# A change to a kernel

A Trainium2 kernel in raw Bass. Each change is traced through the code before it is run; then its result is given, and at the end why.

## The kernel

This version passes the check below. Parts that the changes do not touch are left out, as marked.

~~~python
from contextlib import ExitStack
import concourse.bass as bass
import numpy as np
from concourse import mybir
F32 = mybir.dt.float32
F16 = mybir.dt.float16
BF16 = mybir.dt.bfloat16
ALU = mybir.AluOpType
ACT = mybir.ActivationFunctionType
AX = mybir.AxisListType
B, H, W, DIM = 4, 32, 32, 128
WIN, SHIFT = 8, 4
HEADS, HD = 16, 8
NWIN = (H // WIN) * (W // WIN)
WTOK = WIN * WIN
PAIRS = NWIN * B // 2
TOK = B * H * W
CHUNK = 512
CHUNKS = TOK // CHUNK
TPC = CHUNK // 128
HIDDEN = 4 * DIM
HBLK = HIDDEN // 128
# ... lines 23 to 26 left out
WSCALE = 64.0
MSCALE = 256.0
RSCALE = 1024.0
ROWS = 32
HP = HEADS // 2
MAXROW = 3 * HD
def at(start, size):
    return bass.ds(start, size)
def build(nc, t):
    ctx = ExitStack()
    with ctx:
        def sb(name, shape, dt=F32):
            return ctx.enter_context(nc.sbuf_tensor(name, shape, dt))
        def sem(name):
            return ctx.enter_context(nc.semaphore(name))
# ... lines 42 to 44 left out
        gains = sb("gains", [128, 4])
        w_scaled = sb("w_scaled", [128, 2 * HIDDEN])
# ... lines 47 to 51 left out
        ident = sb("ident", [128, 128])
        ident16 = sb("ident16", [128, 128], F16)
# ... lines 54 to 56 left out
        proj_w16 = sb("proj_w16", [128, 2, DIM], F16)
        proj_b = sb("proj_b", [128, DIM])
        fc1_w = sb("fc1_w", [128, 2 * HIDDEN])
        fc1_w16 = sb("fc1_w16", [128, 2, 2 * HIDDEN], F16)
        fc1_b = sb("fc1_b", [128, 2 * HBLK])
        fc1_bias = sb("fc1_bias", [128, 2 * HBLK])
        fc2_w = sb("fc2_w", [128, HBLK, DIM])
        fc2_ws = sb("fc2_ws", [128, HBLK, DIM])
        cols = sb("cols", [128, 4])
        fg_w = sb("fg_w", [128, 2, 64])
        fg_b = sb("fg_b", [64, 4])
# ... lines 68 to 80 stand in the diff
        q_rows = until_mlp.enter_context(nc.sbuf_tensor("q_rows", [128, 2, HEADS, ROWS], F16))
        k_rows = until_mlp.enter_context(nc.sbuf_tensor("k_rows", [128, 2, HEADS, ROWS], F16))
        k_t = until_mlp.enter_context(nc.sbuf_tensor("k_t", [128, 2, 4, 4, 128], F16))
        ps = ctx.enter_context(nc.psum_tensor("ps", [128, 8, 512], F32))
# ... lines 85 to 88 left out
        rest_loaded = sem("rest_loaded")
        x_loaded = [sem(f"x_loaded{c}") for c in range(CHUNKS)]
# ... lines 91 to 100 left out
        proj_w_lo = sem("proj_w_lo")
# ... lines 102 to 107 left out
        fc1_b_sum = sem("fc1_b_sum")
        fc1_b_ready = sem("fc1_b_ready")
        fc1_w_scaled = sem("fc1_w_scaled")
        fc1_w_hi = sem("fc1_w_hi")
        fc1_w_lo = sem("fc1_w_lo")
        fc2_w_ready = sem("fc2_w_ready")
# ... lines 114 to 144 left out
        rec_done = sem("rec_done")
        norm_done = sem("norm_done")
        def wait(eng, s, value):
# ... lines 148 to 153 stand in the diff
            stats = tmp("stats", [128, CHUNKS, TPC, 6])
            mv = tmp("mv", [128, CHUNKS, TPC, 2])
            veps = tmp("veps", [128, CHUNKS, TPC])
            rstd = tmp("rstd", [128, CHUNKS, TPC])
            nmean = tmp("nmean", [128, CHUNKS, TPC])
            nmr = tmp("nmr", [128, CHUNKS, TPC])
# ... lines 160 to 167 left out
            q_t = tmp("q_t", [128, 2, 4, 128], F16)
            q_t2 = tmp("q_t2", [128, 2, 4, 128], F16)
            mx = tmp("mx", [128, 2, HEADS])
            e_buf = tmp("e_buf", [128, 2, HEADS, WTOK])
# ... lines 172 to 178 stand in the diff
            t2_ps = ps[:, T2_BANK, 0:256].bitcast(F16).rearrange("p (c q) -> p c q", c=4)
            pv_ps = ps[:, PV_BANK, 0:HP * 4 * (HD + 1)].rearrange("p (h e r d) -> p h e r d", h=HP, e=2, r=2)
            FIRST, LAST = -2, PAIRS + 2
            LOOP_FROM, LOOP_TO = 4, PAIRS - 2
            EARLY = 3
            def nothing(c):
                pass
            def peeled(body, norm, low, turn, numbers):
                for n in numbers:
# ... lines 188 to 191 left out
                    if c < CHUNKS:
                        turn(c)
                    if c + 1 < CHUNKS:
# ... lines 195 to 210 stand in the diff
                for j in groups:
                    rows = slice(ROWS * j, ROWS * j + ROWS)
                    last = copy(k_t[rows, u, j], t1_ps[rows, 1])
                return last
            ATTN = ((sel33, "sel33"), (rope, "rope"), (identb, "identb"), (proj_w, "proj_w"))
            REST = ((fc1_w, "fc1_w"), (fc1_b, "fc1_b"), (fc2_w, "fc2_w"), (ident, "ident"), (proj_b, "proj_b"),
                    (cols, "cols"), (fg_w, "fg_w"), (fg_b, "fg_b"), (wv, "wv"), (ones, "ones"))
            @block.sync
            def _(sp):
                for c in range(CHUNKS):
                    sp.dma_start(x_all[:, TPC * c:TPC * c + TPC, :],
                                 t["x"][:, TPC * c:TPC * c + TPC, :]).then_inc(x_loaded[c], 16)
                for dst, name in REST:
                    sp.dma_start(dst[:], t[name]).then_inc(rest_loaded, 16)
            @block.tensor
            def _(pe):
                def ln_turn(c):
# ... lines 228 to 264 left out
                def turn(out, rows):
# ... lines 266 to 269 left out
                def body(n, it, u, parts):
# ... lines 271 to 275 left out
                    if valid(n, -2):
                        wait(pe, rope_done, n + 2)
                        pe.wait_ge(ln_ready, (n + 2) // TPC + 1 if isinstance(n, int) and n < LOOP_FROM else CHUNKS)
                        project(qkv_ps[:, 0:2 * DIM], n + 2, slice(0, 2 * DIM)).then_inc(qk_done, 1)
                    if valid(n, 0):
# ... lines 281 to 283 left out
                        scores(S_BANK, queries(q_t, u), keys(u), it, 0, parts).then_inc(s_done, 1)
                    if valid(n, 1):
                        wait(pe, q2_ready, n)
                        wait(pe, exp_done, n - 1)
                        scores(ST_BANK, keys(v), queries(q_t2, v), it if u else it - 1, 1, parts).then_inc(st_done, 1)
                    if valid(n, -1):
                        wait(pe, lo_done, n + 2)
                        wait(pe, kd_ready, n + 1)
                        wait(pe, ka_ready, n + 1)
                        turn(t1_ps[:, 0], q_rows[:, v])
                        turn(t1_ps[:, 1], k_rows[:, v]).then_inc(t1_done, 1)
                    if isinstance(n, int) and n == PAIRS + 1:
                        pe.wait_ge(rest_loaded, 16 * len(REST))
                        for k in range(2 * HBLK):
                            last = pe.matmul(qkv_ps[:, k:k + 1], fc1_w[:, 128 * k:128 * k + 128], g1b1[:, 3:4],
                                             start=True, stop=True)
                        last.then_inc(fc1_b_sum, 1)
                    if valid(n, 3):
                        wait(pe, plo_done, n - 2)
                        wait(pe, norm_done, n - 3)
                        pe.wait_ge(ln_ready, CHUNKS)
# ... lines 305 to 311 left out
                    if valid(n, 1):
                        wait(pe, vlo_done, n - 1)
                        wait(pe, q2_ready, n)
                        project(v_ps, n - 1, slice(2 * DIM, 3 * DIM)).then_inc(v_done, 1)
                    if valid(n, 0):
                        wait(pe, mlo_done, n + 1)
                        wait(pe, q2_ready, n)
                        turn(t2_ps, q_rows[:, u]).then_inc(t2_done, 1)
                first_steps(pe, lambda n, it, u: body(n, it, u, 1), turn=ln_turn)
                pe.wait_ge(mask_hi, 1)
                pe.wait_ge(mask_known, 1)
# ... lines 323 to 331 stand in the diff
                    dve.memset(rows[:].bitcast(F32), 0.0).then_inc(rows_set, 1)
                dve.wait_ge(rows_set, 3)
                dve.memset(k_rows[:, :, :, MAXROW:MAXROW + 2], MSCALE).then_inc(rows_set, 1)
# ... lines 335 to 355 left out
                dve.tensor_scalar(gains[:], g1b1[:], WSCALE, None, ALU.mult).then_inc(gains_ready, 1)
# ... lines 357 to 381 left out
                def body(n, it, u):
# ... lines 383 to 391 left out
                    if valid(n, 0):
# ... lines 393 to 400 left out
                        dve.scalar_tensor_tensor(out=lo, in0=mx[:, u, :], scalar=-1.0 / MSCALE, in1=hi,
                                                 op0=ALU.mult, op1=ALU.subtract).then_inc(mlo_done, 1)
                    if valid(n, 2):
                        dve.wait_ge(vhi_done, n - 1)
                        for e in range(2):
                            rows = slice(64 * e, 64 * e + 64)
# ... lines 407 to 414 left out
                    if valid(n, 3):
                        i = n - 3
                        dve.wait_ge(pv_done, n - 2)
                        for r in range(2):
                            rows = slice(64 * r, 64 * r + 64)
# ... lines 420 to 422 left out
                        for r in range(2):
                            rows = slice(64 * r, 64 * r + 64)
                            last = dve.tensor_tensor(
                                a_all[rows, at(i, 1)].rearrange("p a e h d -> p h (a e) d"),
# ... lines 427 to 433 stand in the diff
                    act.dma_start(dst[:], t[name]).then_inc(const_loaded, 16)
                for dst, name in ((g1b1, "g1b1"), (qkv_w, "qkv_w"), (qkv_b, "qkv_b")):
                    act.dma_start(dst[:], t[name]).then_inc(qkv_loaded, 16)
                act.dma_start(mask_f[:], t["mask"]).then_inc(mask_loaded, 16)
# ... lines 438 to 441 left out
                def ln_hi_of(c):
# ... lines 443 to 447 left out
                def ln_turned_of(c):
                    act.wait_ge(ln_turned, c + 1)
                    copy(xn_all[:, TPC * c:TPC * c + TPC].rearrange("p t s q -> p (t s q)"),
                         ps[:, PV_BANK, :].bitcast(F16)).then_inc(ln_ready, 1)
# ... lines 452 to 474 left out
                def body(n, it, u):
# ... lines 476 to 487 left out
                    if valid(n, 1):
                        act.wait_ge(v_done, n)
                        wait(act, pv_done, n - 2)
                        for e in range(2):
                            rows = slice(64 * e, 64 * e + 64)
# ... lines 493 to 495 left out
                    if valid(n, -2):
# ... lines 497 to 499 left out
                        copy(k_rows[:, u].rearrange("p h (r d) -> p h r d", d=HD)[:, :, 0:3:2, :],
                             rot[:, u, 1].unsqueeze(2).broadcast_to([128, HEADS, 2, HD])).then_inc(hi_done, 1)
                    if valid(n, 1):
# ... lines 503 to 509 stand in the diff
                                                   (v_hi[0:64, :, :, 0, :, HD:HD + 1], WSCALE),
                                                   (v_hi[64:128, :, :, 1, :, HD:HD + 1], WSCALE))):
                    if k >= 1:
                        pool.wait_ge(v_set, k)
                    pool.memset(part, value).then_inc(v_set, 1)
                pool.wait_ge(v_set, 4)
                pool.wait_ge(const_loaded, 32)
                def ln_rstd_of(c):
                    pool.wait_ge(ln_stats, 2 * c + 2)
                    pool.tensor_tensor(veps[:, c, :], mv[:, c, :, 1], ln_const[:, 1, :], ALU.add).then_inc(ln_pool, 1)
                    pool.tensor_tensor(nmean[:, c, :], mv[:, c, :, 0], ln_const[:, 2, :], ALU.mult).then_inc(ln_pool, 1)
                    pool.wait_ge(ln_pool, 3 * c + 2)
                    pool.tensor_tensor(rstd[:, c, :], veps[:, c, :], ln_const[:, 0, :], ALU.pow).then_inc(ln_pool, 1)
                    pool.wait_ge(ln_pool, 3 * c + 3)
                    pool.tensor_tensor(nmr[:, c, :], nmean[:, c, :], rstd[:, c, :], ALU.mult).then_inc(ln_rstd, 1)
                def ln_lo_of(c):
# ... lines 526 to 541 left out
                def norm(c):
# ... lines 543 to 548 left out
                    if c + 1 == CHUNKS:
                        pool.wait_ge(proj_w_hi, 1)
                        pool.tensor_tensor(proj_w16[:, 1, :], proj_ws[:], proj_w16[:, 0, :], ALU.subtract)\
                            .then_inc(proj_w_lo, 1)
# ... lines 553 to 560 left out
                def body(n, it, u):
                    v = 1 - u
                    if valid(n, -1):
                        pool.wait_ge(hi_done, n + 2)
                        pool.tensor_tensor(q_rows[:, v, :, 16:24], rot[:, v, 0], q_rows[:, v, :, 0:8], ALU.subtract)
                        pool.memset(q_rows[:, v, :, MAXROW:MAXROW + 2], 0.0)
                        pool.tensor_tensor(k_rows[:, v, :, 8:16], rot[:, v, 1], k_rows[:, v, :, 0:8], ALU.subtract)\
                            .then_inc(lo_done, 1)
                    if valid(n, -2):
                        pool.wait_ge(rope_done, n + 3)
                        wait(pool, hi_done, n + 1)
                        pool.tensor_tensor(
                            rot[:, u].rearrange("p a h (s d) -> p (a h) s d", s=2),
                            ta[:, u].rearrange("p a h (s d) -> p (a h) s d", s=2),
                            tb[:, u].rearrange("p a h (s d) -> p (a h) s d", s=2)[:, :, ::-1, :], ALU.add)\
                            .then_inc(r_done, 1)
# ... lines 577 to 855 stand in the diff
        fg_ready = sem("fg_ready")
        v4_done = sem("v4_done")
        v4_ready = sem("v4_ready")
# ... lines 859 to 876 left out
        with ExitStack() as st:
            def tmp(name, shape, dt=F32):
                return st.enter_context(nc.sbuf_tensor(name, shape, dt))
# ... lines 880 to 899 left out
            def steps(eng, body):
                for b in range(-1, B):
                    body(b, b // 2, b % 2, b >= 0, b + 1 < B)
# ... lines 903 to 1066 left out
            def _(sp):
                for u in range(2):
                    sp.sem_inc(stored[u], 32)
                def body(b, half, u, cur, nxt):
                    if cur:
                        for k in range(2):
                            sp.wait_ge(o_ready, b * 2 + k + 1)
                            sp.dma_start(t["out"][at(b, 1), :, 512 * k:512 * k + 512].rearrange("a p n -> (a p) n"),
                                         ob[:, u, 512 * k:512 * k + 512]).then_inc(stored[u], 16)
                steps(sp, body)
                for u in range(2):
                    sp.wait_ge(stored[u], 32 * (B // 2 + 1))
# ... lines 1079 to 1083 left out
    rows = np.broadcast_to(ang[:, None, :], (WIN, WIN, d1)).reshape(WTOK, d1)
    cols = np.broadcast_to(ang[None, :, :], (WIN, WIN, d1)).reshape(WTOK, d1)
# ... lines 1086 to 1110 left out
    fc1_b = L0("fc1_b").reshape(2 * HBLK, 128).T
# ... lines 1112 to 1133 left out
        "fg_w": np.stack([np.tile(L1("Wq"), (1, 4)), np.tile(L1("Wk"), (1, 4))], 1),
        "fg_b": np.stack([np.tile(L1("bq"), 4), np.tile(L1("bk"), 4), lo_f, lo_g], 1),
# ... lines 1136 to 1150 left out
~~~

## The check

Each version is built for the chip and then run in the instruction-level simulator with its race detector on. The run must end, and the outputs must be finite and agree with the reference within bounds. A version can fail by a data race, a semaphore race, a deadlock, NaN or inf, wrong values, a read of memory that it has not written, or a refusal by the build. The simulator fills memory that was never written with NaN and refuses most reads of bytes that still belong to an earlier tile.

## Change 1, to the kernel above

~~~diff
--- before.py
+++ after.py
@@ -68,13 +68,29 @@
         wv = sb("wv", [128, DIM])
         ln_const = sb("ln_const", [128, 3, TPC])
         ones = sb("ones", [128, 128])
-        mask_f = sb("mask_f", [128, 2, NWIN, WTOK])
-        mask16 = sb("mask16", [128, 3, 2, NWIN, WTOK], BF16)
         mask_max = sb("mask_max", [128, 1])
         mask_any = sb("mask_any", [128, 1])
         x_all = sb("x_all", [128, PAIRS, DIM])
         a_all = sb("a_all", [128, PAIRS, 2, HP, HD])
+        ah = sb("ah", [128, 2, TPC, 128], F16)
+        al = sb("al", [128, 2, TPC, 128], F16)
+        a_t = sb("a_t", [128, 2, TPC, 2, 128], F16)
+        xb = sb("xb", [128, 2, TPC, DIM])
+        x1 = sb("x1", [128, 2, TPC, DIM])
+        stats2 = sb("stats2", [128, 2, TPC, 6])
+        mv2 = sb("mv2", [128, 2, TPC, 2])
+        veps2 = sb("veps2", [128, 2, TPC])
+        rstd2 = sb("rstd2", [128, 2, TPC])
+        nmean2 = sb("nmean2", [128, 2, TPC])
+        nmr2 = sb("nmr2", [128, 2, TPC])
+        yn = sb("yn", [128, 2, CHUNK])
+        yh = sb("yh", [128, 2, CHUNK], F16)
+        yl = sb("yl", [128, 2, CHUNK], F16)
+        y_t = sb("y_t", [128, 2, 2, CHUNK], F16)
+        wait_here = sb("wait_here", [128, 1])
         until_mlp = ExitStack()
+        mask_f = until_mlp.enter_context(nc.sbuf_tensor("mask_f", [128, 2, NWIN, WTOK], F32))
+        mask16 = until_mlp.enter_context(nc.sbuf_tensor("mask16", [128, 3, 2, NWIN, WTOK], BF16))
         xn_all = until_mlp.enter_context(nc.sbuf_tensor("xn_all", [128, PAIRS, 2, 128], F16))
         v_hi = until_mlp.enter_context(nc.sbuf_tensor("v_hi", [128, 2, HP, 2, 2, HD + 1], F16))
         v_lo = until_mlp.enter_context(nc.sbuf_tensor("v_lo", [128, 2, HP, 2, 2, HD + 1], F16))
@@ -148,6 +164,234 @@
             if not isinstance(value, int) or value > 0:
                 eng.wait_ge(s, value)
         block = ctx.enter_context(nc.Block())
+        a_hi = sem("a_hi")
+        a_lo = sem("a_lo")
+        a_turned = sem("a_turned")
+        at_ready = sem("at_ready")
+        xb_ready = sem("xb_ready")
+        prj_done = sem("prj_done")
+        x1_ready = sem("x1_ready")
+        l2_stats = sem("l2_stats")
+        l2_pool = sem("l2_pool")
+        l2_rstd = sem("l2_rstd")
+        l2_norm = sem("l2_norm")
+        l2_hi = sem("l2_hi")
+        l2_lo = sem("l2_lo")
+        l2_turned = sem("l2_turned")
+        l2_ready = sem("l2_ready")
+        gate_done = sem("gate_done")
+        up_done = sem("up_done")
+        silu_done = sem("silu_done")
+        h_done = sem("h_done")
+        h_used = sem("h_used")
+        mlp_done = sem("mlp_done")
+        x2_done = sem("x2_done")
+        pads_set = sem("pads_set")
+        AT_BANK, PRJ_BANK, YT_BANK, OUT_BANK = 0, 1, 2, 7
+        GATE_BANK, UP_BANK = (3, 5), (4, 6)
+        QKV_BANK = UP_BANK[0]
+        def in_range(c, lag):
+            return not isinstance(c, int) or 0 <= c - lag < CHUNKS
+        def mlp_pool(pool):
+            def body(c, u):
+                v = 1 - u
+                if in_range(c, 0):
+                    pool.wait_ge(l2_stats, c * 2 + 2)
+                    wait(pool, l2_norm, c - 1)
+                    pool.tensor_tensor(veps2[:, u, :], mv2[:, u, :, 1], ln_const[:, 1, :], ALU.add).then_inc(l2_pool, 1)
+                    pool.tensor_tensor(nmean2[:, u, :], mv2[:, u, :, 0], ln_const[:, 2, :], ALU.mult).then_inc(l2_pool, 1)
+                    pool.wait_ge(l2_pool, c * 3 + 2)
+                    pool.tensor_tensor(rstd2[:, u, :], veps2[:, u, :], ln_const[:, 0, :], ALU.pow).then_inc(l2_pool, 1)
+                    pool.wait_ge(l2_pool, c * 3 + 3)
+                    pool.tensor_tensor(nmr2[:, u, :], nmean2[:, u, :], rstd2[:, u, :], ALU.mult).then_inc(l2_rstd, 1)
+                if in_range(c, -1):
+                    pool.wait_ge(a_hi, c + 2)
+                    wait(pool, a_turned, c)
+                    pool.tensor_tensor(al[:, v].rearrange("p t d -> p (t d)"),
+                                       a_all[:, at(c * TPC + TPC, TPC)].rearrange("p t e h d -> p (t e h d)"),
+                                       ah[:, v].rearrange("p t d -> p (t d)"), ALU.subtract).then_inc(a_lo, 1)
+                if in_range(c, 0):
+                    pool.wait_ge(l2_hi, c + 1)
+                    wait(pool, l2_turned, c - 1)
+                    pool.tensor_tensor(yl[:, u, :], yn[:, u, :], yh[:, u, :], ALU.subtract).then_inc(l2_lo, 1)
+                if in_range(c, -1):
+                    wait(pool, x1_ready, c)
+                    pool.tensor_tensor(xb[:, v], x_all[:, at(c * TPC + TPC, TPC)],
+                                       proj_b[:].unsqueeze(1).broadcast_to([128, TPC, DIM]), ALU.add).then_inc(xb_ready, 1)
+            def weights():
+                pool.wait_ge(fc1_w_hi, 1)
+                pool.tensor_tensor(fc1_w16[:, 1, :], w_scaled[:], fc1_w16[:, 0, :], ALU.subtract).then_inc(fc1_w_lo, 1)
+            def pads():
+                pool.wait_ge(xb_ready, 3)
+                for k, (rows, value) in enumerate(((f_rows[64:128], 0.0), (g_rows[64:128], 0.0), (mh[:], 0.0),
+                                                   (g_rows[64:65], MSCALE), (g_rows[96:97], 1.0))):
+                    wait(pool, pads_set, k)
+                    pool.memset(rows, value).then_inc(pads_set, 1)
+                pool.wait_ge(pads_set, 5)
+            return body, weights, pads
+        def mlp_pe(pe):
+            def fc1(b, v, k):
+                if k == 0:
+                    pe.wait_ge(l2_ready, b + 1)
+                for block_, bank, done, used in ((HBLK + k, GATE_BANK[k % 2], gate_done, silu_done),
+                                                 (k, UP_BANK[k % 2], up_done, h_done)):
+                    wait(pe, used, b * HBLK + k - 1)
+                    for n, (ws, ys) in enumerate(((0, 0), (1, 0), (0, 1))):
+                        last = pe.matmul(ps[:, bank, :], fc1_w16[:, ws, 128 * block_:128 * block_ + 128],
+                                         y_t[:, v, ys, :], start=(n == 0), stop=(n == 2))
+                    last.then_inc(done, 1)
+            def fc2(b, k):
+                if k == 0:
+                    wait(pe, x2_done, b)
+                pe.wait_ge(h_done, b * HBLK + k + 1)
+                pe.matmul(ps[:, OUT_BANK, :], fc2_ws[:, k, :], hid[:, k % 2, :], start=(k == 0), stop=False,
+                          skip_group_check=True).then_inc(h_used, 1)
+            def body(c, u):
+                v = 1 - u
+                if in_range(c, 0):
+                    pe.wait_ge(at_ready, c + 1)
+                    wait(pe, x1_ready, c)
+                    for k in range(TPC):
+                        for n, (xs, ws) in enumerate(((0, 0), (0, 1), (1, 0))):
+                            last = pe.matmul(ps[:, PRJ_BANK, 128 * k:128 * k + 128], a_t[:, u, k, xs, :],
+                                             proj_w16[:, ws, :], start=(k == 0 and n == 0), stop=(n == 2),
+                                             skip_group_check=True)
+                    last.then_inc(prj_done, 1)
+                if in_range(c, 1):
+                    for k in range(HBLK):
+                        fc1(c - 1, v, k)
+                        if 1 <= k < HBLK - 1:
+                            fc2(c - 1, k - 1)
+                if in_range(c, -1):
+                    pe.wait_ge(a_lo, c + 2)
+                    wait(pe, at_ready, c + 1)
+                if in_range(c, 1):
+                    fc2(c - 1, HBLK - 2)
+                if in_range(c, -1):
+                    out = ps[:, AT_BANK, :].bitcast(F16).rearrange("p (t s q) -> p t s q", t=TPC, s=2)
+                    for s, src in enumerate((ah, al)):
+                        for k in range(TPC):
+                            for e in range(2):
+                                for r in range(2):
+                                    rows = slice(64 * r, 64 * r + 64)
+                                    last = pe.transpose(out[rows, k, s, 64 * e:64 * e + 64],
+                                                        src[rows, v, k, 64 * e:64 * e + 64], ident16[rows, rows])
+                    last.then_inc(a_turned, 1)
+                if in_range(c, 0):
+                    pe.wait_ge(l2_lo, c + 1)
+                    wait(pe, l2_ready, c)
+                    out = ps[:, YT_BANK, :].bitcast(F16).rearrange("p (s t q) -> p s t q", s=2, t=TPC)
+                    for s, src in enumerate((yh, yl)):
+                        for k in range(TPC):
+                            last = pe.transpose(out[:, s, k, :], src[:, u, 128 * k:128 * k + 128], ident16[:])
+                    last.then_inc(l2_turned, 1)
+                if in_range(c, 1):
+                    fc2(c - 1, HBLK - 1)
+                    for k in range(TPC):
+                        last = pe.matmul(ps[:, OUT_BANK, 128 * k:128 * k + 128], x1[:, v, k, :], ident[:],
+                                         start=False, stop=True, skip_group_check=True)
+                    last.then_inc(mlp_done, 1)
+            def weights():
+                pass
+            return body, weights
+        def mlp_dve(dve):
+            def hidden(b, k):
+                dve.wait_ge(up_done, b * HBLK + k + 1)
+                dve.wait_ge(silu_done, b * HBLK + k + 1)
+                wait(dve, h_used, b * HBLK + k - 1)
+                dve.scalar_tensor_tensor(out=hid[:, k % 2, :], in0=ps[:, UP_BANK[k % 2], :],
+                                         scalar=fc1_bias[:, k:k + 1], in1=sg[:, k % 2, :], op0=ALU.add,
+                                         op1=ALU.mult).then_inc(h_done, 1)
+            def body(c, u):
+                v = 1 - u
+                if in_range(c, 0):
+                    dve.wait_ge(prj_done, c + 1)
+                    dve.wait_ge(xb_ready, c + 1)
+                    wait(dve, mlp_done, c - 1)
+                    dve.scalar_tensor_tensor(out=x1[:, u].rearrange("p t q -> p (t q)"), in0=ps[:, PRJ_BANK, :],
+                                             scalar=1.0 / WSCALE, in1=xb[:, u].rearrange("p t q -> p (t q)"),
+                                             op0=ALU.mult, op1=ALU.add).then_inc(x1_ready, 1)
+                    dve.wait_ge(x1_ready, c + 1)
+                    wait(dve, l2_rstd, c - 1)
+                    for k in range(TPC):
+                        last = dve.bn_stats(stats2[:, u, k, :], x1[:, u, k, :])
+                    last.then_inc(l2_stats, 1)
+                if in_range(c, 1):
+                    hidden(c - 1, 0)
+                if in_range(c, 0):
+                    dve.wait_ge(l2_stats, c * 2 + 1)
+                    dve.memset(wait_here[:], 0.0)
+                    for k in range(TPC):
+                        last = dve.bn_aggr(mv2[:, u, k, :], stats2[:, u, k, :])
+                    last.then_inc(l2_stats, 1)
+                if in_range(c, 1):
+                    hidden(c - 1, 1)
+                if in_range(c, 0):
+                    dve.wait_ge(l2_rstd, c + 1)
+                    wait(dve, l2_lo, c - 1)
+                    for k in range(TPC):
+                        last = dve.tensor_scalar(yn[:, u, 128 * k:128 * k + 128], x1[:, u, k, :],
+                                                 rstd2[:, u, k:k + 1], nmr2[:, u, k:k + 1], ALU.mult, ALU.add)
+                    last.then_inc(l2_norm, 1)
+                if in_range(c, 1):
+                    hidden(c - 1, 2)
+                    hidden(c - 1, 3)
+                if in_range(c, -1):
+                    dve.wait_ge(a_turned, c + 2)
+                    wait(dve, prj_done, c)
+                    dve.tensor_copy(a_t[:, v].rearrange("p t s q -> p (t s q)"), ps[:, AT_BANK, :].bitcast(F16))\
+                        .then_inc(at_ready, 1)
+                if in_range(c, 0):
+                    dve.wait_ge(l2_turned, c + 1)
+                    dve.tensor_copy(y_t[:, u].rearrange("p s q -> p (s q)"), ps[:, YT_BANK, :].bitcast(F16))\
+                        .then_inc(l2_ready, 1)
+            def weights():
+                dve.wait_ge(fc1_b_sum, 1)
+                dve.tensor_tensor(fc1_bias[:], ps[:, QKV_BANK, 0:2 * HBLK], fc1_b[:], ALU.add).then_inc(fc1_b_ready, 1)
+                dve.wait_ge(fc1_b_ready, 1)
+                dve.tensor_scalar(fc1_bias[:, 0:HBLK], fc1_bias[:, 0:HBLK], WSCALE, None, ALU.mult)\
+                    .then_inc(fc1_b_ready, 1)
+            return body, weights
+        def mlp_act(act):
+            def gate(b, k):
+                act.wait_ge(gate_done, b * HBLK + k + 1)
+                wait(act, h_done, b * HBLK + k - 1)
+                act.activation(sg[:, k % 2, :], ps[:, GATE_BANK[k % 2], :], ACT.Silu,
+                               bias=fc1_bias[:, HBLK + k:HBLK + k + 1], scale=1.0 / WSCALE).then_inc(silu_done, 1)
+            def body(c, u):
+                v = 1 - u
+                if in_range(c, 2):
+                    act.wait_ge(mlp_done, c - 1)
+                    act.activation(x2_all[:, :, at(c * 2 - 4, 2), :],
+                                   ps[:, OUT_BANK, :].rearrange("p (w b q) -> p b w q", w=2, b=B),
+                                   ACT.Identity, bias=cols[:, 0:1], scale=1.0).then_inc(x2_done, 1)
+                if in_range(c, 1):
+                    gate(c - 1, 0)
+                    gate(c - 1, 1)
+                if in_range(c, -1):
+                    act.wait_ge(norm_done, min(c * TPC + 2 * TPC, PAIRS) if isinstance(c, int) else PAIRS)
+                    wait(act, a_turned, c)
+                    wait(act, a_lo, c)
+                    act.activation(ah[:, v].rearrange("p t d -> p (t d)"),
+                                   a_all[:, at(c * TPC + TPC, TPC)].rearrange("p t e h d -> p (t e h d)"), ACT.Copy)\
+                        .then_inc(a_hi, 1)
+                if in_range(c, 1):
+                    gate(c - 1, 2)
+                if in_range(c, 0):
+                    act.wait_ge(l2_norm, c + 1)
+                    wait(act, l2_turned, c - 1)
+                    act.activation(yh[:, u, :], yn[:, u, :], ACT.Copy).then_inc(l2_hi, 1)
+                if in_range(c, 1):
+                    gate(c - 1, 3)
+            def weights():
+                act.activation(w_scaled[:], fc1_w[:], ACT.Identity, bias=0.0, scale=gains[:, 2:3])\
+                    .then_inc(fc1_w_scaled, 1)
+                act.wait_ge(fc1_w_scaled, 1)
+                act.wait_ge(fc1_b_ready, 2)
+                act.activation(fc1_w16[:, 0, :], w_scaled[:], ACT.Copy).then_inc(fc1_w_hi, 1)
+                act.activation(fc2_ws[:].rearrange("p k d -> p (k d)"), fc2_w[:].rearrange("p k d -> p (k d)"), ACT.Copy,
+                               scale=1.0 / WSCALE).then_inc(fc2_w_ready, 1)
+            return body, weights
         with ExitStack() as st:
             def tmp(name, shape, dt=F32):
                 return st.enter_context(nc.sbuf_tensor(name, shape, dt))
@@ -172,7 +416,7 @@
             p_hi = tmp("p_hi", [128, 2, HEADS, WTOK], F16)
             p_lo = tmp("p_lo", [128, 2, HEADS, WTOK], F16)
             rec = tmp("rec", [128, 2, HP, 2])
-            S_BANK, ST_BANK, QKV_BANK, T1_BANK, T2_BANK, PV_BANK = 0, 2, 4, 5, 6, 7
+            S_BANK, ST_BANK, T1_BANK, T2_BANK, PV_BANK = 0, 2, 5, 6, 7
             qkv_ps = ps[:, QKV_BANK, :]
             v_ps = ps[:, T2_BANK, 256:256 + DIM]
             t1_ps = ps[:, T1_BANK, :].bitcast(F16).rearrange("p (a c q) -> p a c q", a=2, c=4)
@@ -195,16 +439,21 @@
                         norm(c + 1)
             def first_steps(eng, body, norm=nothing, low=nothing, turn=nothing):
                 peeled(body, norm, low, turn, range(FIRST, 0))
-            def other_steps(eng, body, norm=nothing, low=nothing, turn=nothing):
+            def other_steps(eng, body, mlp, norm=nothing, low=nothing, turn=nothing):
                 peeled(body, norm, low, turn, range(0, LOOP_FROM))
                 with eng.Fori(LOOP_FROM // 2, LOOP_TO // 2) as it:
                     for u in range(2):
                         body(it * 2 + u, it, u)
                 for n in range(LOOP_TO, LAST + 1):
                     body(n, n // 2, n % 2)
-            def steps(eng, body, **parts):
+                    if n == PAIRS:
+                        mlp[0](-1, 1)
+                    if n == PAIRS + 1:
+                        mlp[1]()
+                        mlp[0](0, 0)
+            def steps(eng, body, mlp, **parts):
                 first_steps(eng, body, **parts)
-                other_steps(eng, body, **parts)
+                other_steps(eng, body, mlp, **parts)
             def valid(n, lag):
                 return not isinstance(n, int) or 0 <= n - lag < PAIRS
             def turned_keys(copy, u, groups):
@@ -323,9 +572,9 @@
                 rest = pe.value_load(mask_any[0:1, 0:1].bitcast(mybir.dt.int32))
                 with pe.If(rest > 0):
                     pe.wait_ge(mask_lo, 1)
-                    other_steps(pe, lambda n, it, u: body(n, it, u, 3), turn=ln_turn)
+                    other_steps(pe, lambda n, it, u: body(n, it, u, 3), mlp_pe(pe), turn=ln_turn)
                 with pe.If(rest < 1):
-                    other_steps(pe, lambda n, it, u: body(n, it, u, 1), turn=ln_turn)
+                    other_steps(pe, lambda n, it, u: body(n, it, u, 1), mlp_pe(pe), turn=ln_turn)
             @block.vector
             def _(dve):
                 for rows in (k_t, q_rows, k_rows):
@@ -427,7 +676,7 @@
                                 pv_ps[rows, :, :, r, 0:HD],
                                 rec[rows, v].unsqueeze(3).broadcast_to([64, HP, 2, HD]), ALU.mult)
                         last.then_inc(norm_done, 1)
-                steps(dve, body, norm=norm)
+                steps(dve, body, mlp_dve(dve), norm=norm)
             @block.scalar
             def _(act):
                 for dst, name in ((ln_const, "ln_const"), (ident16, "ident16")):
@@ -503,7 +752,7 @@
                         act.wait_ge(exp_done, n)
                         wait(act, pv_done, n - 2)
                         copy(p_hi[:, v], e_buf[:, v]).then_inc(phi_done, 1)
-                steps(act, body, norm=ln_hi_of, turn=ln_turned_of)
+                steps(act, body, mlp_act(act), norm=ln_hi_of, turn=ln_turned_of)
             @block.gpsimd
             def _(pool):
                 for k, (part, value) in enumerate(((v_hi[:], 0.0), (v_lo[:], 0.0),
@@ -577,279 +826,40 @@
                     if valid(n, 2):
                         pool.wait_ge(phi_done, n - 1)
                         pool.tensor_tensor(p_lo[:, u], e_buf[:, u], p_hi[:, u], ALU.subtract).then_inc(plo_done, 1)
-                steps(pool, body, norm=norm, low=ln_lo_of)
+                steps(pool, body, mlp_pool(pool), norm=norm, low=ln_lo_of)
         until_mlp.close()
         x2_all = sb("x2_all", [128, B, NWIN, WTOK])
+        sg = sb("sg", [128, 2, CHUNK])
+        hid = sb("hid", [128, 2, CHUNK])
         f_rows = sb("f_rows", [128, 2, NB], F16)
         g_rows = sb("g_rows", [128, 2, NB], F16)
         mh = sb("mh", [128, BT, 64], F16)
-        pads_set = sem("pads_set")
-        a_hi = sem("a_hi")
-        a_lo = sem("a_lo")
-        a_turned = sem("a_turned")
-        at_ready = sem("at_ready")
-        xb_ready = sem("xb_ready")
-        prj_done = sem("prj_done")
-        x1_ready = sem("x1_ready")
-        l2_stats = sem("l2_stats")
-        l2_pool = sem("l2_pool")
-        l2_rstd = sem("l2_rstd")
-        l2_norm = sem("l2_norm")
-        l2_hi = sem("l2_hi")
-        l2_lo = sem("l2_lo")
-        l2_turned = sem("l2_turned")
-        l2_ready = sem("l2_ready")
-        gate_done = sem("gate_done")
-        up_done = sem("up_done")
-        silu_done = sem("silu_done")
-        h_done = sem("h_done")
-        h_used = sem("h_used")
-        mlp_done = sem("mlp_done")
-        x2_done = sem("x2_done")
-        with ExitStack() as st:
-            def tmp(name, shape, dt=F32):
-                return st.enter_context(nc.sbuf_tensor(name, shape, dt))
-            ah = tmp("ah", [128, 2, TPC, 128], F16)
-            al = tmp("al", [128, 2, TPC, 128], F16)
-            a_t = tmp("a_t", [128, 2, TPC, 2, 128], F16)
-            xb = tmp("xb", [128, 2, TPC, DIM])
-            x1 = tmp("x1", [128, 2, TPC, DIM])
-            stats = tmp("stats2", [128, 2, TPC, 6])
-            mv = tmp("mv2", [128, 2, TPC, 2])
-            veps = tmp("veps2", [128, 2, TPC])
-            rstd = tmp("rstd2", [128, 2, TPC])
-            nmean = tmp("nmean2", [128, 2, TPC])
-            nmr = tmp("nmr2", [128, 2, TPC])
-            yn = tmp("yn", [128, 2, CHUNK])
-            yh = tmp("yh", [128, 2, CHUNK], F16)
-            yl = tmp("yl", [128, 2, CHUNK], F16)
-            y_t = tmp("y_t", [128, 2, 2, CHUNK], F16)
-            sg = tmp("sg", [128, 2, CHUNK])
-            hid = tmp("hid", [128, 2, CHUNK])
-            wait_here = tmp("wait_here", [128, 1])
-            AT_BANK, PRJ_BANK, YT_BANK, OUT_BANK = 0, 1, 2, 7
-            GATE_BANK, UP_BANK = (3, 5), (4, 6)
-            def steps(eng, body, weights=lambda: None, pads=lambda: None):
-                body(-1, 1)
-                weights()
-                for c in range(0, 2):
-                    body(c, c % 2)
-                pads()
-                with eng.Fori(1, CHUNKS // 2 - 1) as it:
-                    for u in range(2):
-                        body(it * 2 + u, u)
-                for c in range(CHUNKS - 2, CHUNKS + 2):
-                    body(c, c % 2)
-            def valid(c, lag):
-                return not isinstance(c, int) or 0 <= c - lag < CHUNKS
-            @block.gpsimd
-            def _(pool):
-                pool.wait_ge(norm_done, PAIRS)
-                def body(c, u):
-                    v = 1 - u
-                    if valid(c, 0):
-                        pool.wait_ge(l2_stats, c * 2 + 2)
-                        wait(pool, l2_norm, c - 1)
-                        pool.tensor_tensor(veps[:, u, :], mv[:, u, :, 1], ln_const[:, 1, :], ALU.add).then_inc(l2_pool, 1)
-                        pool.tensor_tensor(nmean[:, u, :], mv[:, u, :, 0], ln_const[:, 2, :], ALU.mult).then_inc(l2_pool, 1)
-                        pool.wait_ge(l2_pool, c * 3 + 2)
-                        pool.tensor_tensor(rstd[:, u, :], veps[:, u, :], ln_const[:, 0, :], ALU.pow).then_inc(l2_pool, 1)
-                        pool.wait_ge(l2_pool, c * 3 + 3)
-                        pool.tensor_tensor(nmr[:, u, :], nmean[:, u, :], rstd[:, u, :], ALU.mult).then_inc(l2_rstd, 1)
-                    if valid(c, -1):
-                        pool.wait_ge(a_hi, c + 2)
-                        wait(pool, a_turned, c)
-                        pool.tensor_tensor(al[:, v].rearrange("p t d -> p (t d)"),
-                                           a_all[:, at(c * TPC + TPC, TPC)].rearrange("p t e h d -> p (t e h d)"),
-                                           ah[:, v].rearrange("p t d -> p (t d)"), ALU.subtract).then_inc(a_lo, 1)
-                    if valid(c, 0):
-                        pool.wait_ge(l2_hi, c + 1)
-                        wait(pool, l2_turned, c - 1)
-                        pool.tensor_tensor(yl[:, u, :], yn[:, u, :], yh[:, u, :], ALU.subtract).then_inc(l2_lo, 1)
-                    if valid(c, -1):
-                        wait(pool, x1_ready, c)
-                        pool.tensor_tensor(xb[:, v], x_all[:, at(c * TPC + TPC, TPC)],
-                                           proj_b[:].unsqueeze(1).broadcast_to([128, TPC, DIM]), ALU.add).then_inc(xb_ready, 1)
-                def weights():
-                    pool.wait_ge(fc1_w_hi, 1)
-                    pool.tensor_tensor(fc1_w16[:, 1, :], w_scaled[:], fc1_w16[:, 0, :], ALU.subtract).then_inc(fc1_w_lo, 1)
-                def pads():
-                    pool.wait_ge(xb_ready, 3)
-                    for k, (rows, value) in enumerate(((f_rows[64:128], 0.0), (g_rows[64:128], 0.0), (mh[:], 0.0),
-                                                       (g_rows[64:65], MSCALE), (g_rows[96:97], 1.0))):
-                        wait(pool, pads_set, k)
-                        pool.memset(rows, value).then_inc(pads_set, 1)
-                    pool.wait_ge(pads_set, 5)
-                steps(pool, body, weights, pads)
-            @block.tensor
-            def _(pe):
-                pe.wait_ge(norm_done, PAIRS)
-                pe.wait_ge(proj_w_lo, 1)
-                def fc1(b, v, k):
-                    if k == 0:
-                        pe.wait_ge(l2_ready, b + 1)
-                    for block_, bank, done, used in ((HBLK + k, GATE_BANK[k % 2], gate_done, silu_done),
-                                                     (k, UP_BANK[k % 2], up_done, h_done)):
-                        wait(pe, used, b * HBLK + k - 1)
-                        for n, (ws, ys) in enumerate(((0, 0), (1, 0), (0, 1))):
-                            last = pe.matmul(ps[:, bank, :], fc1_w16[:, ws, 128 * block_:128 * block_ + 128],
-                                             y_t[:, v, ys, :], start=(n == 0), stop=(n == 2))
-                        last.then_inc(done, 1)
-                def fc2(b, k):
-                    if k == 0:
-                        wait(pe, x2_done, b)
-                    pe.wait_ge(h_done, b * HBLK + k + 1)
-                    pe.matmul(ps[:, OUT_BANK, :], fc2_ws[:, k, :], hid[:, k % 2, :], start=(k == 0), stop=False,
-                              skip_group_check=True).then_inc(h_used, 1)
-                def body(c, u):
-                    v = 1 - u
-                    if valid(c, 0):
-                        pe.wait_ge(at_ready, c + 1)
-                        wait(pe, x1_ready, c)
-                        for k in range(TPC):
-                            for n, (xs, ws) in enumerate(((0, 0), (0, 1), (1, 0))):
-                                last = pe.matmul(ps[:, PRJ_BANK, 128 * k:128 * k + 128], a_t[:, u, k, xs, :],
-                                                 proj_w16[:, ws, :], start=(k == 0 and n == 0), stop=(n == 2),
-                                                 skip_group_check=True)
-                        last.then_inc(prj_done, 1)
-                    if valid(c, 1):
-                        for k in range(HBLK):
-                            fc1(c - 1, v, k)
-                            if 1 <= k < HBLK - 1:
-                                fc2(c - 1, k - 1)
-                    if valid(c, -1):
-                        pe.wait_ge(a_lo, c + 2)
-                        wait(pe, at_ready, c + 1)
-                    if valid(c, 1):
-                        fc2(c - 1, HBLK - 2)
-                    if valid(c, -1):
-                        out = ps[:, AT_BANK, :].bitcast(F16).rearrange("p (t s q) -> p t s q", t=TPC, s=2)
-                        for s, src in enumerate((ah, al)):
-                            for k in range(TPC):
-                                for e in range(2):
-                                    for r in range(2):
-                                        rows = slice(64 * r, 64 * r + 64)
-                                        last = pe.transpose(out[rows, k, s, 64 * e:64 * e + 64],
-                                                            src[rows, v, k, 64 * e:64 * e + 64], ident16[rows, rows])
-                        last.then_inc(a_turned, 1)
-                    if valid(c, 0):
-                        pe.wait_ge(l2_lo, c + 1)
-                        wait(pe, l2_ready, c)
-                        out = ps[:, YT_BANK, :].bitcast(F16).rearrange("p (s t q) -> p s t q", s=2, t=TPC)
-                        for s, src in enumerate((yh, yl)):
-                            for k in range(TPC):
-                                last = pe.transpose(out[:, s, k, :], src[:, u, 128 * k:128 * k + 128], ident16[:])
-                        last.then_inc(l2_turned, 1)
-                    if valid(c, 1):
-                        fc2(c - 1, HBLK - 1)
-                        for k in range(TPC):
-                            last = pe.matmul(ps[:, OUT_BANK, 128 * k:128 * k + 128], x1[:, v, k, :], ident[:],
-                                             start=False, stop=True, skip_group_check=True)
-                        last.then_inc(mlp_done, 1)
-                def weights():
-                    pe.wait_ge(fc1_w_lo, 1)
-                    pe.wait_ge(fc2_w_ready, 1)
-                steps(pe, body, weights)
-            @block.vector
-            def _(dve):
-                def hidden(b, k):
-                    dve.wait_ge(up_done, b * HBLK + k + 1)
-                    dve.wait_ge(silu_done, b * HBLK + k + 1)
-                    wait(dve, h_used, b * HBLK + k - 1)
-                    dve.scalar_tensor_tensor(out=hid[:, k % 2, :], in0=ps[:, UP_BANK[k % 2], :],
-                                             scalar=fc1_bias[:, k:k + 1], in1=sg[:, k % 2, :], op0=ALU.add,
-                                             op1=ALU.mult).then_inc(h_done, 1)
-                def body(c, u):
-                    v = 1 - u
-                    if valid(c, 0):
-                        dve.wait_ge(prj_done, c + 1)
-                        dve.wait_ge(xb_ready, c + 1)
-                        wait(dve, mlp_done, c - 1)
-                        dve.scalar_tensor_tensor(out=x1[:, u].rearrange("p t q -> p (t q)"), in0=ps[:, PRJ_BANK, :],
-                                                 scalar=1.0 / WSCALE, in1=xb[:, u].rearrange("p t q -> p (t q)"),
-                                                 op0=ALU.mult, op1=ALU.add).then_inc(x1_ready, 1)
-                        dve.wait_ge(x1_ready, c + 1)
-                        wait(dve, l2_rstd, c - 1)
-                        for k in range(TPC):
-                            last = dve.bn_stats(stats[:, u, k, :], x1[:, u, k, :])
-                        last.then_inc(l2_stats, 1)
-                    if valid(c, 1):
-                        hidden(c - 1, 0)
-                    if valid(c, 0):
-                        dve.wait_ge(l2_stats, c * 2 + 1)
-                        dve.memset(wait_here[:], 0.0)
-                        for k in range(TPC):
-                            last = dve.bn_aggr(mv[:, u, k, :], stats[:, u, k, :])
-                        last.then_inc(l2_stats, 1)
-                    if valid(c, 1):
-                        hidden(c - 1, 1)
-                    if valid(c, 0):
-                        dve.wait_ge(l2_rstd, c + 1)
-                        wait(dve, l2_lo, c - 1)
-                        for k in range(TPC):
-                            last = dve.tensor_scalar(yn[:, u, 128 * k:128 * k + 128], x1[:, u, k, :],
-                                                     rstd[:, u, k:k + 1], nmr[:, u, k:k + 1], ALU.mult, ALU.add)
-                        last.then_inc(l2_norm, 1)
-                    if valid(c, 1):
-                        hidden(c - 1, 2)
-                        hidden(c - 1, 3)
-                    if valid(c, -1):
-                        dve.wait_ge(a_turned, c + 2)
-                        wait(dve, prj_done, c)
-                        dve.tensor_copy(a_t[:, v].rearrange("p t s q -> p (t s q)"), ps[:, AT_BANK, :].bitcast(F16))\
-                            .then_inc(at_ready, 1)
-                    if valid(c, 0):
-                        dve.wait_ge(l2_turned, c + 1)
-                        dve.tensor_copy(y_t[:, u].rearrange("p s q -> p (s q)"), ps[:, YT_BANK, :].bitcast(F16))\
-                            .then_inc(l2_ready, 1)
-                def weights():
-                    dve.wait_ge(fc1_b_sum, 1)
-                    dve.tensor_tensor(fc1_bias[:], ps[:, QKV_BANK, 0:2 * HBLK], fc1_b[:], ALU.add).then_inc(fc1_b_ready, 1)
-                    dve.wait_ge(fc1_b_ready, 1)
-                    dve.tensor_scalar(fc1_bias[:, 0:HBLK], fc1_bias[:, 0:HBLK], WSCALE, None, ALU.mult)\
-                        .then_inc(fc1_b_ready, 1)
-                steps(dve, body, weights)
-            @block.scalar
-            def _(act):
-                act.wait_ge(norm_done, PAIRS)
-                def gate(b, k):
-                    act.wait_ge(gate_done, b * HBLK + k + 1)
-                    wait(act, h_done, b * HBLK + k - 1)
-                    act.activation(sg[:, k % 2, :], ps[:, GATE_BANK[k % 2], :], ACT.Silu,
-                                   bias=fc1_bias[:, HBLK + k:HBLK + k + 1], scale=1.0 / WSCALE).then_inc(silu_done, 1)
-                def body(c, u):
-                    v = 1 - u
-                    if valid(c, 2):
-                        act.wait_ge(mlp_done, c - 1)
-                        act.activation(x2_all[:, :, at(c * 2 - 4, 2), :],
-                                       ps[:, OUT_BANK, :].rearrange("p (w b q) -> p b w q", w=2, b=B),
-                                       ACT.Identity, bias=cols[:, 0:1], scale=1.0).then_inc(x2_done, 1)
-                    if valid(c, 1):
-                        gate(c - 1, 0)
-                        gate(c - 1, 1)
-                    if valid(c, -1):
-                        wait(act, a_turned, c)
-                        wait(act, a_lo, c)
-                        act.activation(ah[:, v].rearrange("p t d -> p (t d)"),
-                                       a_all[:, at(c * TPC + TPC, TPC)].rearrange("p t e h d -> p (t e h d)"), ACT.Copy)\
-                            .then_inc(a_hi, 1)
-                    if valid(c, 1):
-                        gate(c - 1, 2)
-                    if valid(c, 0):
-                        act.wait_ge(l2_norm, c + 1)
-                        wait(act, l2_turned, c - 1)
-                        act.activation(yh[:, u, :], yn[:, u, :], ACT.Copy).then_inc(l2_hi, 1)
-                    if valid(c, 1):
-                        gate(c - 1, 3)
-                def weights():
-                    act.activation(w_scaled[:], fc1_w[:], ACT.Identity, bias=0.0, scale=gains[:, 2:3])\
-                        .then_inc(fc1_w_scaled, 1)
-                    act.wait_ge(fc1_w_scaled, 1)
-                    act.wait_ge(fc1_b_ready, 2)
-                    act.activation(fc1_w16[:, 0, :], w_scaled[:], ACT.Copy).then_inc(fc1_w_hi, 1)
-                    act.activation(fc2_ws[:].rearrange("p k d -> p (k d)"), fc2_w[:].rearrange("p k d -> p (k d)"), ACT.Copy,
-                                   scale=1.0 / WSCALE).then_inc(fc2_w_ready, 1)
-                steps(act, body, weights)
+        def mlp_steps(eng, body, pads=lambda: None):
+            body(1, 1)
+            pads()
+            with eng.Fori(1, CHUNKS // 2 - 1) as it:
+                for u in range(2):
+                    body(it * 2 + u, u)
+            for c in range(CHUNKS - 2, CHUNKS + 2):
+                body(c, c % 2)
+        @block.gpsimd
+        def _(pool):
+            body, weights, pads = mlp_pool(pool)
+            mlp_steps(pool, body, pads)
+        @block.tensor
+        def _(pe):
+            body, weights = mlp_pe(pe)
+            pe.wait_ge(fc1_w_lo, 1)
+            pe.wait_ge(fc2_w_ready, 1)
+            mlp_steps(pe, body)
+        @block.vector
+        def _(dve):
+            body, weights = mlp_dve(dve)
+            mlp_steps(dve, body)
+        @block.scalar
+        def _(act):
+            body, weights = mlp_act(act)
+            mlp_steps(act, body)
         xg_done = sem("xg_done")
         fg_done = sem("fg_done")
         fg_hi = sem("fg_hi")
~~~

### Trace

1. The diff hunk by hunk.
- Hunk at 68: `mask_f` and `mask16` move into `until_mlp`. `ah`, `al`, `a_t`, `xb`, `x1`, the `*2` statistics, `yn`, `yh`, `yl`, `y_t` and `wait_here` become permanent.
- Hunk at 148: semaphores and `mlp_pool/pe/dve/act` are defined before attention. `QKV_BANK = UP_BANK[0]` is 4. The act body gains a `norm_done` wait.
- Hunk at 195: `other_steps` calls `mlp[0](-1, 1)` after n=32, then `mlp[1]()` and `mlp[0](0, 0)` after n=33; n=34 follows.
- Hunks at 323 to 577: every engine passes its mlp parts.
- Last hunk: `sg` and `hid` are allocated after `until_mlp.close()`. The old phase is removed with its opening waits `norm_done, PAIRS` on all four engines, `proj_w_lo` on PE, and the place of the fc1/fc2 waits.

2. Sizes. PAIRS = 16*4/2 = 32, CHUNKS = 8, TPC = 4. The new permanent buffers take 4*2048 + 5*4096 + 388 = 29060 bytes per partition. The attention total includes left-out lines, so it cannot be formed. The visible buffers leave ample room under the roughly 208 KiB the Trainium skill's SBUF page gives as usable.

3. Does reused memory collide with late attention work? The `until_mlp` offsets are: mask_f 0 to 8192, mask16 to 20480, xn_all to 36864, v_hi and v_lo to 39168, q_rows and k_rows to 43264, k_t to 51456, then the temporaries. The new ones are: x2_all 0 to 16384, sg to 20480, hid to 24576. If the allocator stacks, sg lies on mask16, which PE reads; `gate` waits on `gate_done`, which PE raises after its n=34 work. hid lies on xn_all, read by PE; `hidden` waits on `up_done`. `rec`, still read by dve at n=34, lies above 51456, clear of sg. The size of f_rows depends on unseen NB, but `pads` runs after pool's body(1), behind l2_stats 4, which dve raises after `hidden(0, 0)`. That is behind both PE's and dve's n=34.

4. PSUM banks.
- AT bank 0 was S. The last scores are at n=31, and PE's `wait(pe, mlo_done, n + 1)` reaches 32 at n=31, after dve's maximum. The left-out lines may hold another reader, but the ST scores at n=32 also need q2_ready.
- PRJ bank 1 closes the same way.
- YT bank 2 was ST, read for the exponentials by act at n=32. PE waits on l2_lo 1, which follows l2_hi from act's body(0), later in act's strict FIFO.
- Bank 4 holds the fc1_b sum, read by dve `weights`. PE's up matmul in body(1) waits on l2_ready 1, later on dve.
- Bank 7: fc2 waits on h_done 1, after dve's n=34 read of `pv_ps`.

No conflict shows in these.

5. Is there a deadlock? After n=32, act passes `norm_done` min(-4+8, 32) = 4 and raises a_hi 1; pool raises a_lo 1; PE raises a_turned 1; dve raises at_ready 1. At n=33 PE sums fc1_b; dve raises fc1_b_ready 2; act raises fc1_w_hi; pool raises fc1_w_lo. In body(0): PE prj_done 1, dve l2_stats 2, pool l2_rstd 1, dve l2_norm 1. Act raises a_hi 2 (norm_done 8), ahead of its own l2_norm wait. Pool raises a_lo 2, PE a_turned 2, dve at_ready 2. Then l2_hi, l2_lo, l2_turned and l2_ready follow. PE's n=34 asks norm_done 31, which dve reached at n=33. There is no cycle. In the static loop c=2 asks for PAIRS, already reachable.

6. Does losing PE's `pe.wait_ge(proj_w_lo, 1)` expose `proj_w16`? Pool writes half 1 in `norm(7)`, long before `al`. Pool's a_lo 1 leads to a_turned and at_ready 1, which PE awaits before the projection. The GPSIMD page warns that consecutive Pool instructions are no barrier between cores, yet many semaphored pool instructions lie between: `lo_done` and `plo_done` for every later pair. PE waits on those too. The low half is covered.

7. Now the removed `norm_done, PAIRS` on pool and act. What did it order besides a_all? `proj_b`, `fc1_w`, `fc1_b`, `fc2_w` and `cols` come in the SP loop over `REST`, each raising `rest_loaded` by 16. The only printed wait is PE's, under `n == PAIRS + 1`: `pe.wait_ge(rest_loaded, 16 * len(REST))`. Earlier, `norm_done` 32 needed pair 31, whose PV product PE issues at n=34, after that wait. So 32 carried the loads' completion to pool and act.

8. Pool in body(-1), after its n=32: its waits are `a_hi` 1; `a_turned` -1 and `x1_ready` -1 are skipped by `wait`. Then `pool.tensor_tensor(xb[:, v], x_all[...], proj_b[:]...)`. a_hi 1 follows act's `norm_done` 4. Both signals precede PE's n=33, so PE's load wait cannot be behind them. Could x_loaded cover it? Those are separate semaphores, and the DMA page says completion is not FIFO per issuing engine. Earlier place on SP's queue or long elapsed time does not order this read. So pool's read of `proj_b` has no printed order with the DMA that writes it.

9. Act `weights`, after its n=33: the first instruction is `act.activation(w_scaled[:], fc1_w[:], ...)`, and the wait on `fc1_b_ready` comes only after it. Before it, act's visible waits are a_hi's group with norm_done 4 and attention waits to pair 31, none raised after PE's `rest_loaded` wait: at n=33 act's printed lag-1 stages are out of range. `fc1_w` is thus read unordered with its DMA also. `fc2_w` comes after `fc1_b_ready` 2, which derives from `fc1_b_sum` and PE's wait, so that one is ordered; dve's `fc1_b` read likewise.

10. Could an unseen line wait on `rest_loaded` on pool, or earlier on an engine that feeds it? Left-out lines exist, for instance the mask preparation. The PE wait at n=33 would be redundant if PE had already waited, so an earlier wait on PE is improbable. Nothing printed on pool, act or dve names the semaphore. In time, the transfers would normally have landed, so the bytes would be written and the values right; the fault is the missing order.

11. Weighing. Banks, reused memory and the wait chain close. Two new early reads, `proj_b` on pool and `fc1_w` on act, lost the only visible order with their loads. The pool read is met first, and the race detector should report it on any schedule. The forecast is a data race between the `proj_b` load and the `xb` add.

Verdict before the run: it fails with a data race (chance of passing: 14 in 100).

### Result

The version failed with a data race.

~~~text
RaceCondition: Single-core race (core 0)
READ(fc1_w) without proper synchronization with prior op WRITE(fc1_w) that updates rest_loaded to 16, but this READ only waited on rest_loaded >= 0. The prior op is SDMA packets on HWDGE queue of SP (qSPDynamicHW) engines 0,1,2,3,4,5,6,7,8,9,10,11,12,13,14,15 (#8 on engine 0).
Prior Instruction I-60 :  SP DMACopy out=[dt.float32@fc1_w_set:[[1024, 128], [1, 1024]]] in=[dt.float32@in_fc1_w_set:[[1024, 128], [1, 1024]]] queue=qSPDynamicHW mode=Copy oob_is_err=True cce_op=AluOpType.bypass single_packet=False ant_dge_precooked=True  update:S[rest_loaded]+=16
Current Instruction I-3349 : ACT Activation out=[dt.float32@w_scaled_set:[[1024, 128], [1, 1024]]] in=[dt.float32@fc1_w_set:[[1024, 128], [1, 1024]], 0, dt.float32@gains_set+2:[[4, 128], [1, 1]], 0] func=ActivationFunctionType.Identity  update:S[fc1_w_scaled]++1
~~~

## Trying a fix

Step 9 found it: the ACT read in I-3349 is `weights` reading `fc1_w`, and I-60 is its SP load; `rest_loaded >= 0` means no wait reached ACT. Step 8's `proj_b` read likely shares it. One full-count wait before `a_hi` 1 covers both.

~~~diff
--- before.py
+++ after.py
@@ -370,4 +370,6 @@
                     gate(c - 1, 1)
                 if in_range(c, -1):
+                    if isinstance(c, int) and c == -1:
+                        act.wait_ge(rest_loaded, 16 * len(REST))
                     act.wait_ge(norm_done, min(c * TPC + 2 * TPC, PAIRS) if isinstance(c, int) else PAIRS)
                     wait(act, a_turned, c)
~~~

ACT waits for all ten loads, 160, in `body(-1, 1)`, ahead of its own `weights`. Pool's `xb` add waits on `a_hi` 1, raised after that wait, so `proj_b` is ordered too. The SP loads depend on no MLP step, so no cycle arises, and no later increment of `rest_loaded` exists. The remaining risk is a second lost order in left-out lines or in the reused memory, which the first race could have hidden. Chance of passing: 80 in 100.

The patched version passed the check.

The pass bears out the missing load order: the full count now precedes ACT's `fc1_w` read and, through `a_hi` 1, pool's `proj_b` read. It cures the fault, though whether `proj_b` alone would have failed was not tested, and the patched version was not run on a chip. The first `ah` copy, which reads none of `REST`, gives up its overlap with those loads. Direct waits in ACT's `weights` and before pool's `xb` add would also do.

## Why change 1 failed

The deciding rule stands in the Trainium skill's DMA page: data has landed only once the completion semaphore has its full increment. Before the change, `act.wait_ge(norm_done, PAIRS)` opened the phase, and `norm_done` 32 followed PE's load wait. A chip is exposed too: ACT could read stale weights, though the load is issued early and would usually have landed (not run).

The trace in hindsight. The forecast of a data race was right, and step 9 names the reported pair. The pair that step 11 forecasts, the `proj_b` load and the `xb` add, is not the one the message reports. Step 7 supplied the lost order.

Step 11 is false where it says "The pool read is met first": the run stopped at ACT's `fc1_w` read. Its claim that the detector should report the pool read on any schedule did not hold either. That order fits the printed code, since after `a_hi` 1 ACT has no printed work before `weights()`, while pool must still do the `al` subtract before `xb`.

Step 8's `proj_b` fault follows from the printed waits but was not reported; the patched version orders it through `a_hi`. Step 10 rested on a guess about left-out lines; the message settles it for ACT only. Steps 4 and 6 lean on left-out lines too; the patched version leaves those places as they were and passed, so the check found no fault there.

Step 5 calls the loop that begins at c=2 static; it is the `Fori` loop, where `c` is not an int, which is why ACT asks for `PAIRS` there.

Step 1 is false where it puts the removed `norm_done, PAIRS` waits on all four engines: the diff removes them from pool, PE and ACT. The old vector block had none.

To carry over. When a phase-opening wait such as `norm_done, PAIRS` is removed to overlap two phases, list every DMA-loaded operand the engine now reads early, and check that a wait ahead of each read still follows that load's full completion count.
